# A change to a kernel

A Trainium2 kernel in Tile. Each change is traced through the code before it is run; then its result is given, and at the end why.

## The inputs

From the reference program:

~~~python
kernel_name = 'mk_hybrid_d1_jaxref_r8_52dbc0'
~~~

The reference program's inputs, by name, type and shape:

~~~text
L0_attn_a_x: float32 [4, 1024, 128]
L0_attn_a_Wq: float32 [128, 128]
L0_attn_a_Wk: float32 [128, 128]
L0_attn_a_Wv: float32 [128, 128]
L0_attn_a_Wo: float32 [128, 128]
L0_attn_b_ln_g: float32 [128]
L0_attn_b_ln_b: float32 [128]
L0_attn_b_W_in: float32 [128, 512]
L0_attn_b_conv_w: float32 [256, 4]
L0_attn_b_conv_b: float32 [256]
L0_attn_b_W_xp: float32 [256, 40]
L0_attn_b_W_dt: float32 [8, 256]
L0_attn_b_b_dt: float32 [256]
L0_attn_b_A_log: float32 [256, 16]
L0_attn_b_D_param: float32 [256]
L0_attn_b_W_out: float32 [256, 128]
L0_attn_b_res_scale: float32 [1]
L0_ffn_k0: bool [256, 512]
L0_ffn_k1: bool [512, 512]
L0_ffn_k2: bool [512, 128]
L0_ffn_s0: float32 []
L0_ffn_s1: float32 []
L0_ffn_s2: float32 []
~~~

## The kernel

This version passes the check below. Parts that the changes do not touch are left out, as marked.

~~~python
from contextlib import ExitStack, contextmanager
from itertools import chain
import concourse.bass as bass
import concourse.tile as tile
from concourse import bass_utils, mybir
from concourse._compat import with_exitstack
F32 = mybir.dt.float32
BF16 = mybir.dt.bfloat16
I32 = mybir.dt.int32
U8 = mybir.dt.uint8
F32R = mybir.dt.float32r
AF = mybir.ActivationFunctionType
ALU = mybir.AluOpType
AX = mybir.AxisListType
PSUM = bass.MemoryType.PSUM
P = 128
B, T, C = 4, 1024, 128
NP = B // 2
R = 64
NT = T // R
H, HD = 16, 8
W = 32
# ... lines 23 to 25 left out
FF = 512
E, N, DC, DR = 256, 16, 4, 8
NH = E // P
CH = 512
@with_exitstack
def hybrid_kernel(ctx: ExitStack, tc: tile.TileContext, x, Wq, Wk, Wv, Wo, ln_g, ln_b, W_in, conv_w,
# ... lines 32 to 34 left out
    class InOrder:
        def __init__(self, engine):
            self.engine = engine
# ... lines 38 to 42 left out
    ve, te, sc, gp = (InOrder(e) for e in (nc.vector, nc.tensor, nc.scalar, nc.gpsimd))
    const = ctx.enter_context(tc.tile_pool(name="const", bufs=1))
    xpool = ctx.enter_context(tc.tile_pool(name="xpool", bufs=1))
    small = ctx.enter_context(tc.tile_pool(name="small", bufs=4))
    dram = ctx.enter_context(tc.tile_pool(name="dram", bufs=1, space=bass.MemoryType.DRAM))
    pools = []
    def bank(name):
        return pools[-1].tile([P, CH], F32, tag="ps", name=name)
    @contextmanager
    def banks(n):
        with tc.tile_pool(name=f"psum{len(pools)}", bufs=n, space=PSUM) as pool:
            pools.append(pool)
            yield
            pools.pop()
    xs = []
    for bp in range(NP):
# ... lines 59 to 61 left out
        for bp in range(NP):
# ... lines 63 to 69 left out
    ident = const.tile([P, P], F32, name="ident")
# ... lines 71 to 73 left out
    spread = const.tile([P, N, P], BF16, name="spread")
    def tables():
        with tc.tile_pool(name="setup", bufs=1) as setup:
# ... lines 77 to 104 left out
    def ln_stats(src, name):
        st = small.tile([P, 4, 6], F32, tag="st", name=f"st_{name}")
        mv = small.tile([P, 4, 2], F32, tag="mv", name=f"mv_{name}")
        for i in range(4):
            ve.bn_stats(st[:, i, :], src[:, i, :])
            ve.bn_aggr(mv[:, i, :], st[:, i, :])
        rs = small.tile([P, 4], F32, tag="rs", name=f"rs_{name}")
        gp.tensor_scalar_add(rs, mv[:, :, 1:2].rearrange("p m o -> p (m o)"), EPS)
        gp.tensor_tensor(rs, rs, minus_half, ALU.pow)
        return mv, rs
    def ln_apply(dst, src, stats, name):
        mv, rs = stats
        nm = small.tile([P, 4], F32, tag="nm", name=f"nm_{name}")
        ve.scalar_tensor_tensor(nm, mv[:, :, 0:1].rearrange("p m o -> p (m o)"), -1.0, rs, ALU.mult, ALU.mult)
        for i in range(4):
            sc.activation(dst[:, i, :], src[:, i, :], AF.Identity, bias=nm[:, i : i + 1], scale=rs[:, i : i + 1])
    def attention(actx):
        wp = actx.enter_context(tc.tile_pool(name="attw", bufs=1))
        ap2 = actx.enter_context(tc.tile_pool(name="att2", bufs=2))
# ... lines 124 to 126 left out
        tiles = [(bp, m) for bp in range(NP) for m in range(NT)]
# ... lines 128 to 144 left out
        def weights_in():
            wt = spare("wt")
            for i in range(4):
                te.transpose(wt[:, i * C : (i + 1) * C], wsrc[i], ident)
            sc.copy(wqkv.rearrange("p i c -> p (i c)"), wt[:, : 3 * C])
            sc.copy(woT, wt[:, 3 * C :])
        rs = wp.tile([P, NP, NT], F32, name="rs_a")
        nm = wp.tile([P, NP, NT], F32, name="nm_a")
        def stats(bp, c):
            ms = slice(4 * c, 4 * c + 4)
            st = small.tile([P, 4, 6], F32, tag="sta", name=f"sta{bp}_{c}", bufs=2)
            mv = small.tile([P, 4, 2], F32, tag="mva", name=f"mva{bp}_{c}", bufs=2)
            for i in range(4):
                ve.bn_stats(st[:, i, :], xs[bp][:, 4 * c + i, :])
                ve.bn_aggr(mv[:, i, :], st[:, i, :])
            sd = small.tile([P, 4], F32, tag="sda", name=f"sda{bp}_{c}", bufs=2)
            sc.activation(sd, mv[:, :, 1:2].rearrange("p m o -> p (m o)"), AF.Sqrt, bias=eps_t)
            ve.reciprocal(rs[:, bp, ms], sd)
            ve.scalar_tensor_tensor(
                nm[:, bp, ms], mv[:, :, 0:1].rearrange("p m o -> p (m o)"), -1.0, rs[:, bp, ms], ALU.mult, ALU.mult
            )
        kv = [ap2.tile([P, NT, 2 * C], F32, name=f"kv{bp}", tag="kv") for bp in range(NP)]
        vS = [ap2.tile([P, C, NT], F32, name=f"vS{bp}", tag="vS") for bp in range(NP)]
        prep = {}
        def prep_steps(cc):
            bp, c = divmod(cc, NT // 4)
            xn = ap2.tile([P, 4, C], F32, name=f"xn{cc}", tag="xn")
            for i in range(4):
                m = 4 * c + i
                sc.activation(
                    xn[:, i, :], xs[bp][:, m, :], AF.Identity, bias=nm[:, bp, m : m + 1], scale=rs[:, bp, m : m + 1]
                )
            tp = spare(f"tp{cc}")
            for i in range(4):
                te.transpose(tp[:, i * P : (i + 1) * P], xn[:, i, :], ident)
            yield
            xnT = ap2.tile([P, CH], F32, name=f"xnT{cc}", tag="xnT")
            sc.copy(xnT, tp)
            pq, pk = spare(f"pq{cc}"), spare(f"pk{cc}")
            te.matmul(pq, wqkv[:, 0, :], xnT, start=True, stop=True)
            te.matmul(pk, wqkv[:, 1, :], xnT, start=True, stop=True)
            def project(i):
                pn = spare(f"pn{cc}_{i}")
                te.matmul(
                    pn[:, : 3 * C], xnT[:, i * P : (i + 1) * P], wqkv.rearrange("p i c -> p (i c)"),
# ... lines 190 to 192 left out
            qs = ap2.tile([P, 4, C], F32, name=f"qs{cc}", tag="qs")
            def keep_rows(i, pn):
                m = 4 * c + i
                sc.copy(qs[:, i], pn[:, :C])
                sc.copy(kv[bp][:, m], pn[:, C : 3 * C])
                sc.copy(vS[bp][:, :, m], pn[:, 2 * C : 3 * C])
            yield
            qT = ap3.tile([P, CH], F32, name=f"qT{cc}", tag="qT")
            sc.copy(qT, pq)
            kT = ap2.tile([P, CH], F32, name=f"kT{cc}", tag="kT")
            sc.copy(kT, pk)
            kx = kxs[cc % 2]
            for h in range(H):
                rows = slice(h * HD, (h + 1) * HD)
                nc.sync.dma_start(kx[rows, :, h % HB, :], kT[rows, :].rearrange("p (t x) -> p t x", t=4))
            for i0 in (0, 2):
                pn = project(i0), project(i0 + 1)
                yield
                keep_rows(i0, pn[0])
                keep_rows(i0 + 1, pn[1])
            vd = dram.tile([4, P, C], F32, name=f"vd{cc}")
            nc.sync.dma_start(vd.rearrange("t p c -> p t c"), kv[bp][:, 4 * c : 4 * c + 4, C:])
            vr = ap2.tile([P, 16, C], F32, name=f"vr{cc}", tag="vr")
# ... lines 216 to 220 left out
        S, E, rdens, win, prods, prodv, ew, psum, outs = ({} for _ in range(9))
        def scores(i):
            bp, m = tiles[i]
            qT, kx, _, _ = prep[i // 4]
# ... lines 225 to 227 left out
            for g in range(4):
                rows = slice(g * W, (g + 1) * W)
                for hf in range(2):
                    ch = slice(hf * 64, hf * 64 + 64)
                    heads = slice(hf * HB, (hf + 1) * HB)
                    q = qT[ch, q0 + g * W : q0 + (g + 1) * W]
                    te.matmul(
                        ps[rows, heads, 0, :], q, kx[ch, i % 4, :, g * W : (g + 1) * W], start=True, stop=True
                    )
                    if g % 2:
                        before = kx[ch, i % 4, :, (g - 1) * W : g * W]
                    elif m:
                        before = before_tile[ch, :, (g + 1) * W : (g + 2) * W]
                    else:
                        continue
                    te.matmul(ps[rows, heads, 1, :], q, before, start=True, stop=True)
            S[i] = ap2.tile([P, H, W + NT], F32, name=f"S{i}", tag="S")
            sc.copy(S[i][:, :, :W], ps[:, :, 0, :])
        def product(i):
            bp, m = tiles[i]
            if m:
                prods[i] = ap3.tile([P, NT - 1, C], F32, name=f"prod{i}", tag="prod")
                gp.tensor_tensor(
                    prods[i][:, :m], kv[bp][:, :m, :C],
                    prep[i // 4][2][:, i % 4 : i % 4 + 1, :].to_broadcast([P, m, C]), ALU.mult,
                )
        def softmax_scores(i):
            bp, m = tiles[i]
            n = W + m
            ps, s = psum.pop(("s", i)), S[i]
            if m:
                ve.copy_predicated(
                    s[:, :, :W], prev_mask.unsqueeze(1).to_broadcast([P, H, W]), ps[:, :, 1, :]
                )
                ve.tensor_reduce(
                    s[:, :, W:n].rearrange("p h m -> p m h"),
                    prods.pop(i)[:, :m].rearrange("p m (h d) -> p m h d", h=H), AX.X, ALU.add,
                )
            else:
                for g in range(4):
                    rows = slice(g * W, (g + 1) * W)
                    data = ps[rows, :, 1, :] if g % 2 else neg[rows].unsqueeze(2).to_broadcast([W, H, W])
                    ve.copy_predicated(
                        s[rows, :, :W], prev_mask[rows].unsqueeze(1).to_broadcast([W, H, W]), data
# ... lines 272 to 274 left out
            ve.tensor_tensor(s[:, :, :n], s[:, :, :n], mx.unsqueeze(2).to_broadcast([P, H, n]), ALU.subtract)
        def softmax_exp(i):
            n = W + tiles[i][1]
            E[i] = ap2.tile([P, H, W + NT], F32, name=f"E{i}", tag="E")
            sc.activation(E[i][:, :, :n], S.pop(i)[:, :, :n], AF.Exp, scale=SCALE)
        def softmax_sum(i):
            bp, m = tiles[i]
            n = W + m
            den = small.tile([P, H], F32, name=f"den{i}", tag="den")
            ve.tensor_reduce(den, E[i][:, :, :n], AX.X, ALU.add)
            rdens[i] = small.tile([P, H], F32, name=f"rden{i}", tag="rden")
            ve.reciprocal(rdens[i], den)
        def normalise(i):
            bp, m = tiles[i]
            n = W + m
            rden = rdens.pop(i)
            win[i] = ap2.tile([P, H, W], F32, name=f"ew{i}", tag="ew")
            gp.tensor_tensor(win[i], E[i][:, :, :W], rden.unsqueeze(2).to_broadcast([P, H, W]), ALU.mult)
            if m:
                er = E[i][:, :, W:n]
                gp.tensor_tensor(er, er, rden.unsqueeze(2).to_broadcast([P, H, m]), ALU.mult)
                prodv[i] = ap3.tile([P, C, NT - 1], F32, name=f"prodv{i}", tag="prod")
                gp.tensor_tensor(
                    prodv[i][:, :, :m].rearrange("p (h d) m -> p h d m", h=H),
                    vS[bp][:, :, :m].rearrange("p (h d) m -> p h d m", h=H),
                    er.unsqueeze(2).to_broadcast([P, H, HD, m]), ALU.mult,
                )
            del E[i]
        def weights(i):
            pt = spare(f"pt{i}")
            e = win.pop(i).rearrange("p h k -> p (h k)")
            for j in range(4):
                te.transpose(pt[:, j * P : (j + 1) * P], e[:, j * P : (j + 1) * P], ident)
            pt3 = pt.rearrange("p (a q) -> p a q", q=W)
            eo = ap2.tile([P, 16, W], F32, name=f"eo{i}", tag="eo")
            ve.tensor_tensor(eo, pt3, own_t.unsqueeze(1).to_broadcast([P, 16, W]), ALU.mult)
            ep = ap2.tile([P, 16, W], F32, name=f"ep{i}", tag="ep")
            if long(i):
                ve.tensor_tensor(ep, pt3, prev_t.unsqueeze(1).to_broadcast([P, 16, W]), ALU.mult)
            else:
                sc.copy(ep.rearrange("p a q -> p (a q)"), pt)
            ew[i] = eo, ep
        def long(i):
            return tiles[i][1] >= NT // 2
        def weights_before(i):
            if not long(i):
                eo, ep = ew[i]
                gp.tensor_sub(ep, ep, eo)
        def strided(i):
            bp, m = tiles[i]
            if m:
                outs[i] = ap2.tile([P, C], F32, name=f"or{i}", tag="or")
                ve.tensor_reduce(outs[i], prodv.pop(i)[:, :, :m], AX.X, ALU.add)
        def spread_values(i):
            vr = prep[i // 4][3]
            for a in range(4):
                rows = slice(a * W, (a + 1) * W)
                src = vr[rows, i % 4 * 4 : i % 4 * 4 + 4].rearrange("k g (j a d) -> k (g j) a d", j=4, d=HD)
                dst = vbs[i % 4][rows].rearrange("k g (j a d) -> k (g j) a d", j=4, d=HD)
                sc.copy(dst[:, :, a], src[:, :, a])
        def values(i):
            bp, m = tiles[i]
            eo, ep = (t.rearrange("p (j g) q -> p j g q", g=4) for t in ew.pop(i))
            vb, before = vbs[i % 4], vbs[(i - 1) % 4]
            pa = spare(f"pa{i}").rearrange("p (g j q) -> p g j q", g=4, j=4)
            for g in range(4):
                te.matmul(pa[:, g], vb[:, g], eo[:, :, g], start=g == 0, stop=False, skip_group_check=True)
            for g in range(4):
                if g % 2 or m:
                    te.matmul(
                        pa[:, g], vb[:, g - 1] if g % 2 else before[:, g + 1], ep[:, :, g],
# ... lines 346 to 348 left out
            for j in range(4):
                rows = slice(j * W, (j + 1) * W)
                sc.copy(oT[rows].rearrange("c (g q) -> c g q", g=4), pa[rows, :, j])
            orT = None
            if m:
                pot = spare(f"pot{i}")
                te.transpose(pot[:, :P], outs.pop(i), ident)
                orT = ap2.tile([P, P], F32, name=f"orT{i}", tag="orT")
                sc.copy(orT, pot[:, :P])
            outs[i] = oT, orT
        def project_out(i):
            bp, m = tiles[i]
            oT, orT = outs.pop(i)
            py = outs[i] = spare(f"py{i}")[:, :C]
            te.matmul(py, oT, woT, start=True, stop=orT is None)
            if orT is not None:
                te.matmul(py, orT, woT, start=False, stop=True)
        def residual(i):
            bp, m = tiles[i]
            ve.tensor_add(xs[bp][:, m, :], xs[bp][:, m, :], outs.pop(i))
        LEAD = 6
        preps = {}
        last = len(tiles)
        for i in range(-LEAD, last + 4):
            def at(k, stage):
                if 0 <= i + k < last:
                    stage(i + k)
            cc, step = divmod(i + LEAD, 4)
            if i < 0 and i + LEAD < NT // 4:
                for bp in range(NP):
                    stats(bp, i + LEAD)
# ... lines 380 to 386 left out
            at(-4, residual)
            at(-3, values)
            at(0, softmax_scores)
            at(1, scores)
            if step == 0 and cc < last // 4:
                preps[cc] = prep_steps(cc)
            for k in list(preps):
                next(preps[k], None)
            at(-2, spread_values)
            at(0, softmax_exp)
            at(-2, strided)
            at(-2, weights_before)
    with ExitStack() as actx:
        keep.append(True)
# ... lines 401 to 422 stand in the diff
                if w.may():
                    w.run()
    fw = ctx.enter_context(tc.tile_pool(name="ffnw", bufs=1))
    fx = ctx.enter_context(tc.tile_pool(name="ffnx", bufs=2))
    with tc.tile_pool(name="kload", bufs=1) as kl:
        k0s = kl.tile([P, 2, FF], U8, name="k0s")
        nc.gpsimd.dma_start(k0s, k0.rearrange("(i p) f -> p i f", p=P))
        k1s = kl.tile([P, 4, FF], U8, name="k1s")
        nc.gpsimd.dma_start(k1s, k1.rearrange("(i p) f -> p i f", p=P))
        k2s = kl.tile([P, 4, C], U8, name="k2s")
        nc.gpsimd.dma_start(k2s, k2.rearrange("(i p) f -> p i f", p=P))
        scal = fw.tile([P, 4], F32, name="scal")
        for i, s in enumerate((s0, s1, s2, res_scale)):
            nc.gpsimd.dma_start(scal[:, i : i + 1], s.partition_broadcast(P))
# ... lines 437 to 440 left out
        ve.tensor_sub(sign, sign, below)
        total = fw.tile([P, 1], F32, name="total")
        ve.tensor_mul(below, scal[:, 0:2], sign)
        ve.tensor_scalar_mul(below, below, 2.0)
        ve.tensor_mul(total, below[:, 0:1], below[:, 1:2])
        ve.tensor_mul(total, total, scal[:, 2:3])
        twice = fw.tile([P, 2], F32, name="twice")
        ve.tensor_scalar_mul(twice, sign, 2.0)
        w0 = fw.tile([P, FF], F32R, name="w0")
        diff = kl.tile([P, FF], F32, name="diff")
        ve.tensor_sub(diff, k0s[:, 0], k0s[:, 1])
        ve.tensor_scalar_mul(w0, diff, twice[:, 0:1])
        w1 = fw.tile([P, 4, FF], F32R, name="w1")
# ... lines 454 to 538 stand in the diff
        return t
    g_t, b_t = vec("ln_g", ln_g, 1), vec("ln_b", ln_b, 1)
    cb_t, bdt_t, dp_t = vec("cb", conv_b, NH), vec("bdt", b_dt, NH), vec("dp", D_param, NH)
    w_in = mw.tile([P, 2 * E], F32, name="w_in")
    nc.sync.dma_start(w_in, W_in)
    cw = mw.tile([P, NH, DC], F32, name="cw")
    nc.gpsimd.dma_start(cw, conv_w.rearrange("(h p) k -> p h k", p=P))
    w_xp = mw.tile([P, NH, 6 * N + DR], F32, name="w_xp")
    xp = W_xp.rearrange("(h p) r -> p h r", p=P)
    for i in range(3):
        nc.gpsimd.dma_start(w_xp[:, :, 2 * N * i : 2 * N * (i + 1)], xp[:, :, DR:])
    nc.gpsimd.dma_start(w_xp[:, :, 6 * N :], xp[:, :, :DR])
    w_dt = mw.tile([6 * N + DR, E], F32, name="w_dt")
    nc.gpsimd.dma_start(w_dt[6 * N :, :], W_dt)
    a_t = mw.tile([P, NH, N], F32, name="a_t")
    nc.gpsimd.dma_start(a_t, A_log.rearrange("(h p) n -> p h n", p=P))
    sc.activation(a_t, a_t, AF.Exp)
    ve.tensor_scalar_mul(a_t, a_t, -1.0)
    w_out = mw.tile([P, NH, C], F32, name="w_out")
    nc.sync.dma_start(w_out, W_out.rearrange("(h p) c -> p h c", p=P))
    conv_d = mw.tile([P, NH, DC, P], F32, name="conv_d")
    skip_d = mw.tile([P, NH, P], F32, name="skip_d")
    for h in range(NH):
# ... lines 562 to 821 stand in the diff
        "L0_attn_b_W_out", "L0_attn_b_res_scale", "L0_ffn_k0", "L0_ffn_k1", "L0_ffn_k2",
        "L0_ffn_s0", "L0_ffn_s1", "L0_ffn_s2"]
def kernel(**inputs):
    import numpy as np
    import concourse.bacc as bacc
    nc = bacc.Bacc("TRN2", target_bir_lowering=False, num_devices=1)
    arrays, args = {}, []
    for name in _INS:
        a = np.ascontiguousarray(inputs[name])
        if a.ndim == 0:
            a = a.reshape(1)
        arrays[f"in_{name}_dram"] = a
        args.append(nc.dram_tensor(f"in_{name}_dram", a.shape, mybir.dt.from_np(a.dtype), kind="ExternalInput").ap())
    args.append(nc.dram_tensor("out_0_dram", (B, T, C), F32, kind="ExternalOutput").ap())
# ... lines 836 to 839 left out
~~~

## The check

Each version is built for the chip and then run in the instruction-level simulator with its race detector on. The run must end, and the outputs must be finite and agree with the reference within bounds. A version can fail by a data race, a semaphore race, a deadlock, NaN or inf, wrong values, a read of memory that it has not written, or a refusal by the build. The simulator fills memory that was never written with NaN and refuses most reads of bytes that still belong to an earlier tile. Tile gives a tile its slot at its first write; tiles of one tag take their slots in the order in which the code first writes them, while other ready work may be reordered; a deadlock over slots is found when the kernel is built.

## Change 1, to the kernel above

~~~diff
--- before.py
+++ after.py
@@ -401,22 +401,19 @@
         attention(actx)
         keep.clear()
     class Piece:
-        def __init__(self, banks=0, evict=False, same=False, ready=None):
-            self.banks, self.evict, self.same, self.ready = banks, evict, same, ready
-    FILL, FILL2, EVICT, NEXT, SAME = Piece(1), Piece(2), Piece(evict=True), Piece(), Piece(same=True)
+        def __init__(self, banks=0, us=0.0, evict=False, same=False, ready=None):
+            self.banks, self.us, self.evict, self.same, self.ready = banks, us, evict, same, ready
+    EVICT, NEXT, SAME = Piece(evict=True), Piece(), Piece(same=True)
+    def fill(us, banks=1):
+        return Piece(banks, us)
     class Work:
-        def __init__(self, pieces, length, first, last):
-            self.pieces, self.length, self.first, self.last = pieces, length, first, last
-            self.done, self.turn = 0, None
+        def __init__(self, pieces):
+            self.pieces = pieces
             self.next = next(pieces, None)
         def run(self):
-            if not self.next.evict:
-                self.done += 1
             self.next = next(self.pieces, None)
         def may(self):
             return self.next is not None and (self.next.ready is None or self.next.ready())
-        def due(self, i):
-            return self.done < self.length * (i + 1 - self.first) / (self.last + 1 - self.first)
     def weave(*works):
         while any(w.next for w in works):
             for w in works:
@@ -454,85 +451,82 @@
         ve.tensor_scalar(w1, k1s, twice[:, 1:2], sign[:, 1:2], ALU.mult, ALU.subtract)
         w2 = fw.tile([P, 4, C], F32R, name="w2")
         ve.tensor_scalar(w2, k2s, 2.0, -1.0, ALU.mult, ALU.add)
-    fed = {}
-    MLP_PIECES = (NT // 4) * 10
-    NORM_PIECES = (NT // 4) * 5
-    PRE_PIECES = 2 * 14
-    OUT_PIECES = NT // 4
-    def mlp(bp, tag, store, hp=None):
+    fed = set()
+    CT = NT // 4
+    HALF = CT // 2
+    def mlp(bp, c, tag, split, pool, store=False):
         xt = xs[bp]
-        parts = 1 if hp is None else 2
-        kind = F32 if hp is None else F32R
+        parts = 2 if split else 1
+        kind = F32R if split else F32
         def wt(w):
-            return w.bitcast(F32) if hp is None else w
+            return w if split else w.bitcast(F32)
         def evict(dst, src, relu):
             if relu:
                 sc.activation(dst[:, 0], src, AF.Relu)
             else:
                 sc.copy(dst[:, 0], src)
-            if hp is not None:
+            if split:
                 high = dst[:, 0].bitcast(F32)
                 if relu:
                     ve.scalar_tensor_tensor(dst[:, 1], src, 0.0, high, ALU.max, ALU.subtract)
                 else:
                     ve.tensor_sub(dst[:, 1], src, high)
-        for c in range(NT // 4):
-            u = f"{tag}{bp}_{c}"
-            tiles = xt[:, 4 * c : 4 * c + 4, :]
-            yield NEXT
-            stats = ln_stats(tiles, f"f{u}")
-            yield NEXT
-            xn = fx.tile([P, 4, C], F32, name=f"fxn{u}", tag="fxn")
-            ln_apply(xn, tiles, stats, f"f{u}")
-            yield FILL
-            tp = bank(f"ftp{u}")
+        u = f"{tag}{bp}_{c}"
+        tiles = xt[:, 4 * c : 4 * c + 4, :]
+        yield NEXT
+        stats = ln_stats(tiles, f"f{u}")
+        yield NEXT
+        xn = fx.tile([P, 4, C], F32, name=f"fxn{u}", tag="fxn")
+        ln_apply(xn, tiles, stats, f"f{u}")
+        yield fill(1.2)
+        tp = bank(f"ftp{u}")
+        for i in range(4):
+            te.transpose(tp[:, i * P : (i + 1) * P], xn[:, i, :], ident)
+        yield EVICT
+        xnT = pool.tile([P, 2, CH], kind, name=f"fxnT{u}", tag="fxnT")
+        evict(xnT, tp, False)
+        h1 = pool.tile([P, 4, 2, CH], kind, name=f"h1{u}", tag="h1")
+        h2 = pool.tile([P, 4, CH], F32, name=f"h2{u}", tag="h2")
+        for f0 in (0, 2):
+            yield fill(1.0 if split else 1.8, 2)
+            pf = [bank(f"pf{u}_{f0 + f}") for f in range(2)]
+            for f in range(2):
+                w = wt(w0[:, (f0 + f) * P : (f0 + f + 1) * P])
+                for s in range(parts):
+                    te.matmul(pf[f], w, xnT[:, s], start=s == 0, stop=s == parts - 1)
+            yield EVICT
+            for f in range(2):
+                evict(h1[:, f0 + f], pf[f], True)
+        for f in range(4):
+            yield fill(2.0 if split else 3.5)
+            pg = bank(f"pg{u}_{f}")
             for i in range(4):
-                te.transpose(tp[:, i * P : (i + 1) * P], xn[:, i, :], ident)
+                w = wt(w1[:, i, f * P : (f + 1) * P])
+                for s in range(parts):
+                    te.matmul(pg, w, h1[:, i, s], start=i + s == 0, stop=i == 3 and s == parts - 1)
             yield EVICT
-            xnT = (hp or f2).tile([P, parts, CH], kind, name=f"fxnT{u}", tag="fxnT")
-            evict(xnT, tp, False)
-            h1 = (hp or f1).tile([P, 4, parts, CH], kind, name=f"h1{u}", tag="h1")
-            h2 = (hp or f1).tile([P, 4, parts, CH], kind, name=f"h2{u}", tag="h2")
-            for f0 in (0, 2):
-                yield FILL2
-                pf = [bank(f"pf{u}_{f0 + f}") for f in range(2)]
-                for f in range(2):
-                    w = wt(w0[:, (f0 + f) * P : (f0 + f + 1) * P])
-                    for s in range(parts):
-                        te.matmul(pf[f], w, xnT[:, s], start=s == 0, stop=s == parts - 1)
-                yield EVICT
-                for f in range(2):
-                    evict(h1[:, f0 + f], pf[f], True)
+            sc.activation(h2[:, f], pg, AF.Relu)
+        yield fill(3.9)
+        po = bank(f"pfo{u}")
+        for i in range(4):
             for f in range(4):
-                yield FILL
-                pg = bank(f"pg{u}_{f}")
-                for i in range(4):
-                    w = wt(w1[:, i, f * P : (f + 1) * P])
-                    for s in range(parts):
-                        te.matmul(pg, w, h1[:, i, s], start=i + s == 0, stop=i == 3 and s == parts - 1)
-                yield EVICT
-                evict(h2[:, f], pg, True)
-            yield FILL
-            po = bank(f"pfo{u}")
-            for i in range(4):
-                for f in range(4):
-                    for s in range(parts):
-                        te.matmul(
-                            po[:, i * C : (i + 1) * C], h2[:, f, s, i * P : (i + 1) * P], wt(w2[:, f]),
-                            start=f + s == 0, stop=f == 3 and s == parts - 1,
-                        )
-            yield EVICT
-            xc = tiles.rearrange("p m c -> p (m c)")
-            ve.scalar_tensor_tensor(xc, po, total, xc, ALU.mult, ALU.add)
-            if store:
-                for b2 in range(2):
-                    nc.sync.dma_start(
-                        out[2 * bp + b2].rearrange("(m r) c -> r m c", r=R)[:, 4 * c : 4 * c + 4, :],
-                        xt[b2 * R : (b2 + 1) * R, 4 * c : 4 * c + 4, :],
-                    )
-            fed[tag, bp] = c + 1
+                te.matmul(
+                    po[:, i * C : (i + 1) * C], h2[:, f, i * P : (i + 1) * P], w2[:, f].bitcast(F32),
+                    start=f == 0, stop=f == 3,
+                )
+        yield EVICT
+        xc = tiles.rearrange("p m c -> p (m c)")
+        ve.scalar_tensor_tensor(xc, po, total, xc, ALU.mult, ALU.add)
+        if store:
+            for b2 in range(2):
+                nc.sync.dma_start(
+                    out[2 * bp + b2].rearrange("(m r) c -> r m c", r=R)[:, 4 * c : 4 * c + 4, :],
+                    xt[b2 * R : (b2 + 1) * R, 4 * c : 4 * c + 4, :],
+                )
+        fed.add((tag, bp, c))
     mw = ctx.enter_context(tc.tile_pool(name="mamw", bufs=1))
-    mn = ctx.enter_context(tc.tile_pool(name="mamn", bufs=1))
+    mn = ctx.enter_context(tc.tile_pool(name="mamn", bufs=2))
+    f1 = ctx.enter_context(tc.tile_pool(name="ffn1", bufs=1))
     def vec(name, src, n):
         t = mw.tile([P, n], F32, name=name)
         nc.gpsimd.dma_start(t, src.rearrange("(h p) -> p h", p=P))
@@ -562,260 +556,298 @@
         for k in range(DC):
             gp.tensor_scalar_mul(conv_d[:, h, k], ident, cw[:, h, k : k + 1])
         gp.tensor_scalar_mul(skip_d[:, h], ident, dp_t[:, h : h + 1])
-    def mamba_norm(bp):
-        xnT = mn.tile([P, 2, T], F32, name=f"mxnT{bp}", tag="mxnT")
-        mamba_in[bp] = xnT
-        for c in range(NT // 4):
-            u = f"{bp}_{c}"
-            tiles = xs[bp][:, 4 * c : 4 * c + 4, :]
-            yield Piece(ready=lambda c=c: fed.get(("a", bp), 0) > c)
-            stats = ln_stats(tiles, f"z{u}")
+    tails = [mw.tile([P, NH, DC - 1], F32, name=f"tail{b2}") for b2 in range(2)]
+    carry = [mw.tile([P, NH, N], F32, name=f"carry{b2}") for b2 in range(2)]
+    parts_in_order = [(b, f) for bp in range(NP) for f in range(2) for b in (2 * bp, 2 * bp + 1)]
+    order_of = {k: i for i, k in enumerate(parts_in_order)}
+    PAIRS = N // 2
+    units = [(b, f, h, j) for b, f in parts_in_order for h in range(NH) for j in range(PAIRS)]
+    PER = NH * PAIRS
+    mamba_in, mamba_pre, prepared = {}, {}, set()
+    now = [0]
+    def mamba_norm(bp, c):
+        u = f"{bp}_{c}"
+        f = c // HALF
+        tiles = xs[bp][:, 4 * c : 4 * c + 4, :]
+        before = order_of[2 * bp, f] - 4
+        yield Piece(
+            ready=lambda: ("a", bp, c) in fed and (before < 0 or parts_in_order[before + 1] in prepared)
+        )
+        stats = ln_stats(tiles, f"z{u}")
+        yield NEXT
+        z = fx.tile([P, 4, C], F32, name=f"z{u}", tag="z")
+        ln_apply(z, tiles, stats, f"z{u}")
+        gp.tensor_add(tiles, tiles, z)
+        yield NEXT
+        stats = ln_stats(z, f"n{u}")
+        yield NEXT
+        xn = fx.tile([P, 4, C], F32, name=f"mxn{u}", tag="fxn")
+        ln_apply(xn, z, stats, f"n{u}")
+        if c % HALF == 0:
+            mamba_in[bp, f] = mn.tile([P, 2, CH], F32, name=f"mxnT{bp}_{f}", tag="mxnT")
+        yield fill(1.2)
+        tp = bank(f"mtp{u}")
+        for i in range(4):
+            te.transpose(tp[:, i * P : (i + 1) * P], xn[:, i, :], ident)
+        yield EVICT
+        t0 = c % HALF * 4 * R
+        ve.tensor_scalar(
+            mamba_in[bp, f][:, :, t0 : t0 + 4 * R].rearrange("p b (m r) -> p m b r", r=R),
+            tp.rearrange("p (m b r) -> p m b r", b=2, r=R), g_t, b_t, ALU.mult, ALU.add,
+        )
+        fed.add(("n", bp, c))
+    def mamba_pre_half(b, f):
+        bp, b2, k = b // 2, b % 2, order_of[b, f]
+        yield Piece(
+            ready=lambda: all(("n", bp, c) in fed for c in range(f * HALF, (f + 1) * HALF))
+            and (k < 2 or now[0] >= (k - 1) * PER + 3)
+            and (k < 3 or ("o", *parts_in_order[k - 3]) in fed),
+            same=True,
+        )
+        v = f"{b}_{f}"
+        xnT = mamba_in[bp, f][:, b2, :]
+        u = m1.tile([P, NH, CH + DC - 1], F32, name=f"u{v}", tag="zu")
+        gate = m2.tile([P, NH, CH], F32, name=f"gate{v}", tag="gate", bufs=3)
+        u2 = m2.tile([P, NH, CH], F32, name=f"u2{v}", tag="u2")
+        dt = m2.tile([P, NH, CH], F32, name=f"dt{v}", tag="dt")
+        du = m2.tile([P, NH, CH], F32, name=f"du{v}", tag="du")
+        bc = m2.tile([6 * N, CH], BF16, name=f"bc{v}", tag="bc")
+        bd = dram.tile([N, CH], F32, name=f"bd{v}")
+        dtl = m1.tile([6 * N + DR, CH], F32, name=f"dtl{v}", tag="dtl")
+        mamba_pre[b, f] = gate, u2, dt, du, bc, bd
+        if f:
+            gp.tensor_copy(u[:, :, : DC - 1], tails[b2])
+        else:
+            gp.memset(u[:, :, : DC - 1], 0.0)
+        yield fill(1.8, 2)
+        pu = [bank(f"pu{v}_{h}") for h in range(NH)]
+        for h in range(NH):
+            te.matmul(pu[h], w_in[:, h * P : (h + 1) * P], xnT, start=True, stop=True)
+        yield EVICT
+        for h in range(NH):
+            sc.copy(u[:, h, DC - 1 :], pu[h])
+        if f == 0:
+            gp.tensor_copy(tails[b2], u[:, :, CH:])
+        yield fill(1.8, 2)
+        pz = [bank(f"pz{v}_{h}") for h in range(NH)]
+        for h in range(NH):
+            te.matmul(pz[h], w_in[:, E + h * P : E + (h + 1) * P], xnT, start=True, stop=True)
+        yield EVICT
+        for h in range(NH):
+            sc.activation(gate[:, h], pz[h], AF.Silu)
+        for h in range(NH):
+            yield fill(3.5)
+            pc = bank(f"pc{v}_{h}")
+            for k in range(DC):
+                te.matmul(pc, conv_d[:, h, k], u[:, h, k : k + CH], start=k == 0, stop=k == DC - 1)
+            yield EVICT
+            sc.activation(u2[:, h], pc, AF.Silu, bias=cb_t[:, h : h + 1])
+        yield fill(1.8)
+        px = bank(f"px{v}")
+        for h in range(NH):
+            te.matmul(px[: 6 * N + DR], w_xp[:, h], u2[:, h], start=h == 0, stop=h == NH - 1)
+        yield EVICT
+        sc.copy(bc, px[: 6 * N])
+        sc.copy(dtl[6 * N :], px[6 * N : 6 * N + DR])
+        sc.copy(dtl[:N], px[:N])
+        nc.sync.dma_start(bd, dtl[:N])
+        res = m1.tile([P, CH], F32, name=f"res{v}", tag="res")
+        ve.tensor_sub(res[: 4 * N], px[: 4 * N], bc[: 4 * N])
+        yield SAME
+        ve.tensor_copy(bc[: 4 * N], res[: 4 * N])
+        ve.tensor_sub(res[: 2 * N], res[: 2 * N], bc[: 2 * N])
+        ve.tensor_copy(bc[: 2 * N], res[: 2 * N])
+        yield fill(1.8, 2)
+        pd = [bank(f"pd{v}_{h}") for h in range(NH)]
+        for h in range(NH):
+            te.matmul(pd[h], w_dt[6 * N :, h * P : (h + 1) * P], dtl[6 * N :], start=True, stop=True)
+        yield EVICT
+        e = m1.tile([P, NH, CH], F32, name=f"e{v}", tag="e")
+        for h in range(NH):
+            sc.activation(e[:, h], pd[h], AF.Abs, bias=bdt_t[:, h : h + 1])
+            ve.tensor_scalar(dt[:, h], pd[h], bdt_t[:, h : h + 1], 0.0, ALU.add, ALU.max)
+        sc.activation(e, e, AF.Exp, scale=-1.0)
+        yield NEXT
+        w = m1.tile([P, NH, CH], F32, name=f"w{v}", tag="w")
+        ve.tensor_scalar_add(w, e, 1.0)
+        flat = [t.rearrange("p h t -> p (h t)") for t in (e, w)]
+        ve.scalar_tensor_tensor(flat[0], flat[1], 1.0, flat[0], ALU.subtract, ALU.subtract)
+        yield NEXT
+        sc.activation(w, w, AF.Ln)
+        for h in range(NH):
             yield NEXT
-            z = fx.tile([P, 4, C], F32, name=f"z{u}", tag="z")
-            ln_apply(z, tiles, stats, f"z{u}")
-            gp.tensor_add(tiles, tiles, z)
+            gp.tensor_sub(w[:, h], w[:, h], e[:, h])
+            gp.tensor_add(dt[:, h], dt[:, h], w[:, h])
             yield NEXT
-            stats = ln_stats(z, f"n{u}")
-            yield NEXT
-            xn = fx.tile([P, 4, C], F32, name=f"mxn{u}", tag="fxn")
-            ln_apply(xn, z, stats, f"n{u}")
-            yield FILL
-            tp = bank(f"mtp{u}")
+            gp.tensor_mul(du[:, h], dt[:, h], u2[:, h])
+        prepared.add((b, f))
+    def mamba_out(b, f):
+        yield Piece(ready=lambda: ("g", b, f) in fed, same=True)
+        xt, gate = xs[b // 2], mamba_pre[b, f][0]
+        rows = slice((b % 2) * R, (b % 2 + 1) * R)
+        for q in range(HALF):
+            yield fill(2.2)
+            po = bank(f"pmo{b}_{f}{q}")
             for i in range(4):
-                te.transpose(tp[:, i * P : (i + 1) * P], xn[:, i, :], ident)
-            yield EVICT
-            ve.tensor_scalar(
-                xnT[:, :, c * 4 * R : (c + 1) * 4 * R].rearrange("p b (m r) -> p m b r", r=R),
-                tp.rearrange("p (m b r) -> p m b r", b=2, r=R), g_t, b_t, ALU.mult, ALU.add,
-            )
-            fed["n", bp] = c + 1
-    chunks = [slice(c * CH, (c + 1) * CH) for c in range(T // CH)]
-    mamba_in, mamba_pre, prepared = {}, {}, set()
-    def mamba_pre_batch(b):
-        yield Piece(ready=lambda: fed.get(("n", b // 2), 0) >= NT // 8, same=True)
-        xnT = mamba_in[b // 2][:, b % 2, :]
-        u = m1.tile([P, NH, T + DC - 1], F32, name=f"u{b}", tag="zu")
-        gate = m2.tile([P, NH, T], F32, name=f"gate{b}", tag="gate")
-        u2 = [m2.tile([P, T], F32, name=f"u2{b}_{h}", tag="u2", bufs=3) for h in range(NH)]
-        dt = m2.tile([P, NH, T], F32, name=f"dt{b}", tag="dt")
-        du = m2.tile([P, NH, T], F32, name=f"du{b}", tag="du")
-        bc = m2.tile([6 * N, T], BF16, name=f"bc{b}", tag="bc")
-        bd = dram.tile([N, T], F32, name=f"bd{b}")
-        dtl = m1.tile([6 * N + DR, T], F32, name=f"dtl{b}", tag="dtl")
-        mamba_pre[b] = gate, u2, dt, du, bc, bd
-        gp.memset(u[:, :, : DC - 1], 0.0)
-        for c, cols in enumerate(chunks):
-            yield Piece(2, ready=lambda c=c: fed.get(("n", b // 2), 0) >= (c + 1) * NT // 8)
-            pu = [bank(f"pu{b}_{h}{c}") for h in range(NH)]
-            for h in range(NH):
-                te.matmul(pu[h], w_in[:, h * P : (h + 1) * P], xnT[:, cols], start=True, stop=True)
-            yield EVICT
-            for h in range(NH):
-                sc.copy(u[:, h, DC - 1 + c * CH : DC - 1 + (c + 1) * CH], pu[h])
-            yield FILL2
-            pz = [bank(f"pz{b}_{h}{c}") for h in range(NH)]
-            for h in range(NH):
-                te.matmul(pz[h], w_in[:, E + h * P : E + (h + 1) * P], xnT[:, cols], start=True, stop=True)
-            yield EVICT
-            for h in range(NH):
-                sc.activation(gate[:, h, cols], pz[h], AF.Silu)
-            for h in range(NH):
-                yield FILL
-                pc = bank(f"pc{b}_{h}{c}")
-                for k in range(DC):
-                    te.matmul(
-                        pc, conv_d[:, h, k], u[:, h, k + c * CH : k + (c + 1) * CH], start=k == 0, stop=k == DC - 1
-                    )
-                yield EVICT
-                sc.activation(u2[h][:, cols], pc, AF.Silu, bias=cb_t[:, h : h + 1])
-            yield FILL
-            px = bank(f"px{b}_{c}")
-            for h in range(NH):
-                te.matmul(px[: 6 * N + DR], w_xp[:, h], u2[h][:, cols], start=h == 0, stop=h == NH - 1)
-            yield EVICT
-            sc.copy(bc[:, cols], px[: 6 * N])
-            sc.copy(dtl[6 * N :, cols], px[6 * N : 6 * N + DR])
-            sc.copy(dtl[:N, cols], px[:N])
-            nc.sync.dma_start(bd[:, cols], dtl[:N, cols])
-            res = m1.tile([P, CH], F32, name=f"res{b}_{c}", tag="res")
-            ve.tensor_sub(res[: 4 * N], px[: 4 * N], bc[: 4 * N, cols])
-            yield SAME
-            ve.tensor_copy(bc[: 4 * N, cols], res[: 4 * N])
-            ve.tensor_sub(res[: 2 * N], res[: 2 * N], bc[: 2 * N, cols])
-            ve.tensor_copy(bc[: 2 * N, cols], res[: 2 * N])
-            yield FILL2
-            pd = [bank(f"pd{b}_{h}{c}") for h in range(NH)]
-            for h in range(NH):
-                te.matmul(
-                    pd[h], w_dt[6 * N :, h * P : (h + 1) * P], dtl[6 * N :, cols], start=True, stop=True
-                )
-            yield EVICT
-            e = m1.tile([P, NH, CH], F32, name=f"e{b}_{c}", tag="e")
-            for h in range(NH):
-                sc.activation(e[:, h], pd[h], AF.Abs, bias=bdt_t[:, h : h + 1])
-                ve.tensor_scalar(dt[:, h, cols], pd[h], bdt_t[:, h : h + 1], 0.0, ALU.add, ALU.max)
-            sc.activation(e, e, AF.Exp, scale=-1.0)
-            yield NEXT
-            w = m1.tile([P, NH, CH], F32, name=f"w{b}_{c}", tag="w")
-            ve.tensor_scalar_add(w, e, 1.0)
-            flat = [t.rearrange("p h t -> p (h t)") for t in (e, w)]
-            ve.scalar_tensor_tensor(flat[0], flat[1], 1.0, flat[0], ALU.subtract, ALU.subtract)
-            yield NEXT
-            sc.activation(w, w, AF.Ln)
-            for h in range(NH):
-                yield NEXT
-                gp.tensor_sub(w[:, h], w[:, h], e[:, h])
-                gp.tensor_add(dt[:, h, cols], dt[:, h, cols], w[:, h])
-                yield NEXT
-                gp.tensor_mul(du[:, h, cols], dt[:, h, cols], u2[h][:, cols])
-        prepared.add(b)
-    def mamba_out(b):
-        xt, gate = xs[b // 2], mamba_pre[b][0]
-        rows = slice((b % 2) * R, (b % 2 + 1) * R)
-        for q in range(NT // 4):
-            yield FILL
-            po = bank(f"pmo{b}_{q}")
-            for i in range(4):
-                m = 4 * q + i
+                t0 = (4 * q + i) * R
                 for h in range(NH):
                     te.matmul(
-                        po[rows, i * C : (i + 1) * C], gate[:, h, m * R : (m + 1) * R], w_out[:, h],
+                        po[rows, i * C : (i + 1) * C], gate[:, h, t0 : t0 + R], w_out[:, h],
                         start=h == 0, stop=h == NH - 1,
                     )
             yield EVICT
-            xc = xt[rows, 4 * q : 4 * q + 4, :].rearrange("p m c -> p (m c)")
+            c = f * HALF + q
+            xc = xt[rows, 4 * c : 4 * c + 4, :].rearrange("p m c -> p (m c)")
             ve.scalar_tensor_tensor(xc, po[rows, :], scal[rows, 3:4], xc, ALU.mult, ALU.add)
-            fed["o", b] = q + 1
-    states = [(b, h, n) for b in range(B) for h in range(NH) for n in range(N)]
-    PER = NH * N
+        fed.add(("o", b, f))
     def scans(wide, other, ready):
         bss, dbs, das, hss, pcs = {}, {}, {}, {}, {}
         py = {}
+        last = len(units) - 1
         def load_b(i):
-            if i < len(states):
-                b, _, n = states[i]
-                ready(b)
-                bss[i] = m2.tile([P, T], F32, name=f"bs{i}", tag="bs", bufs=3)
-                nc.sync.dma_start(bss[i], mamba_pre[b][5][n, :].partition_broadcast(P))
+            if i <= last:
+                b, f, _, j = units[i]
+                ready(b, f)
+                bss[i] = m2.tile([P, 2, CH], F32, name=f"bs{i}", tag="bs", bufs=3)
+                nc.sync.dma_start(bss[i], mamba_pre[b, f][5][2 * j : 2 * j + 2, :].partition_broadcast(P))
         def drive(i):
-            if i < len(states):
-                b, h, n = states[i]
-                dbs[i] = m2.tile([P, T], F32, name=f"db{i}", tag="db", bufs=3)
-                gp.tensor_tensor(dbs[i], mamba_pre[b][3][:, h], bss.pop(i), ALU.mult)
-        def decay(i):
-            if i < len(states):
-                b, h, n = states[i]
-                das[i] = wide.tile([P, T], F32, name=f"da{i}", tag="da")
-                sc.activation(das[i], mamba_pre[b][2][:, h], AF.Exp, scale=a_t[:, h, n : n + 1])
-        def pair(i):
-            if 0 <= i < len(states):
-                gp.tensor_add(hss[i + 1], hss[i + 1], hss.pop(i))
+            if i <= last:
+                b, f, h, _ = units[i]
+                dbs[i] = m2.tile([P, 2, CH], F32, name=f"db{i}", tag="db", bufs=3)
+                gp.tensor_tensor(
+                    dbs[i], mamba_pre[b, f][3][:, h].unsqueeze(1).to_broadcast([P, 2, CH]), bss.pop(i), ALU.mult
+                )
+        def decay(i, k):
+            if i <= last:
+                b, f, h, j = units[i]
+                n = 2 * j + k
+                das[i, k] = wide.tile([P, CH], F32, name=f"da{i}_{k}", tag="da", bufs=2)
+                sc.activation(das[i, k], mamba_pre[b, f][2][:, h], AF.Exp, scale=a_t[:, h, n : n + 1])
+        def fold(i):
+            if 0 <= i <= last:
+                gp.tensor_add(hss[i][:, 0], hss[i][:, 0], hss[i][:, 1])
         def total(i):
-            if i < 0:
+            if not 0 <= i <= last:
                 return
-            b, h, n = states[i]
-            if n == 1:
-                py[b, h] = wide.tile([P, T], F32, name=f"pys{b}_{h}", tag="pys")
-                for cols in chunks:
-                    te.matmul(py[b, h][:, cols], skip_d[:, h], mamba_pre[b][1][h][:, cols], start=True, stop=False)
-            hs = hss.pop(i)
-            for cols in chunks:
-                te.matmul(py[b, h][:, cols], ident, hs[:, cols], start=False, stop=n == N - 1)
+            b, f, h, j = units[i]
+            if j == 0:
+                py[b, f, h] = wide.tile([P, CH], F32, name=f"pys{b}_{f}{h}", tag="pys")
+                te.matmul(py[b, f, h], skip_d[:, h], mamba_pre[b, f][1][:, h], start=True, stop=False)
+            te.matmul(py[b, f, h], ident, hss.pop(i)[:, 0], start=False, stop=j == PAIRS - 1)
         def gated(i):
-            if i >= 0 and states[i][2] == N - 1:
-                b, h, _ = states[i]
-                gate = mamba_pre[b][0]
-                ve.tensor_mul(gate[:, h], gate[:, h], py.pop((b, h)))
+            if not 0 <= i <= last:
+                return
+            b, f, h, j = units[i]
+            if j == PAIRS - 1:
+                gate = mamba_pre[b, f][0]
+                ve.tensor_mul(gate[:, h], gate[:, h], py.pop((b, f, h)))
+                if h == NH - 1:
+                    fed.add(("g", b, f))
         for i in range(3):
             load_b(i)
         for i in range(2):
             drive(i)
-        decay(0)
-        for i, (b, h, n) in enumerate(states):
+        for k in range(2):
+            decay(0, k)
+        for i, (b, f, h, j) in enumerate(units):
+            now[0] = i
             load_b(i + 3)
             drive(i + 2)
-            if n % 2 == 0:
-                pair(i - 2)
-            hss[i] = m2.tile([P, T], F32, name=f"hs{i}", tag="hs", bufs=4)
-            ve.tensor_tensor_scan(hss[i], das.pop(i), dbs.pop(i), 0.0, ALU.mult, ALU.add)
-            pc = wide.tile([P, T], F32, name=f"pcc{i}", tag="pcc")
-            for cols in chunks:
-                te.matmul(pc[:, cols], spread[: 6 * N, n, :], mamba_pre[b][4][:, cols], start=True, stop=True)
-            if n % 2:
-                total(i - 2)
-            other(i, False)
-            decay(i + 1)
-            ve.tensor_tensor(hss[i], hss[i], pc, ALU.mult)
-            gated(i - 2)
-            other(i, True)
-        pair(len(states) - 2)
-        total(len(states) - 1)
-        gated(len(states) - 1)
+            fold(i - 1)
+            hs = hss[i] = m2.tile([P, 2, CH], F32, name=f"hs{i}", tag="hs", bufs=4)
+            db = dbs.pop(i)
+            for k in range(2):
+                n = 2 * j + k
+                first = carry[b % 2][:, h, n : n + 1] if f else 0.0
+                ve.tensor_tensor_scan(hs[:, k], das.pop((i, k)), db[:, k], first, ALU.mult, ALU.add)
+            if f == 0:
+                ve.tensor_copy(carry[b % 2][:, h, 2 * j : 2 * j + 2].unsqueeze(2), hs[:, :, CH - 1 :])
+            pc = wide.tile([P, 2, CH], F32, name=f"pcc{i}", tag="pcc")
+            for k in range(2):
+                te.matmul(
+                    pc[:, k], spread[: 6 * N, 2 * j + k, :], mamba_pre[b, f][4], start=True, stop=True
+                )
+            evictions()
+            for k in range(2):
+                decay(i + 1, k)
+            pieces(0.5)
+            ve.tensor_tensor(hs, hs, pc, ALU.mult)
+            gated(i - 3)
+            total(i - 2)
+            evictions()
+            pieces(0.5)
+        fold(last)
+        for i in (last - 1, last):
+            gated(i - 1)
+            total(i)
+        gated(last)
+    SPARE = 3
+    RATE = 3.0
     works = []
+    owed = [0.0]
     def evictions():
         for w in works:
             while w.next is not None and w.next.evict:
                 w.run()
-    def pieces(i, paced=True):
-        banks_left = 2
+    def pieces(share, forced=False):
+        owed[0] = min(owed[0] + share * RATE, RATE)
+        left = SPARE
         for w in works:
             moved = False
-            while w.may() and not w.next.evict and w.next.banks <= banks_left and not (paced and not w.due(i)):
-                if moved and not w.next.same:
+            while w.may() and not w.next.evict and w.next.banks <= left:
+                if (moved and not w.next.same) or (w.next.us and owed[0] <= 0 and not forced):
                     break
-                banks_left -= w.next.banks
+                left -= w.next.banks
+                owed[0] -= w.next.us
                 w.run()
                 moved = True
-        works[:] = [w for w in works if w.next is not None]
-    def ready(b):
-        while b not in prepared:
+    def ready(b, f):
+        while (b, f) not in prepared:
             evictions()
-            pieces(0, paced=False)
-    def other(i, late):
-        if not late:
-            evictions()
-            return
-        b, h, n = states[i]
-        if h == 0 and n == 1 and b:
-            works.insert(0, Work(mamba_out(b - 1), OUT_PIECES, i, i + 3))
-            if b == 2:
-                works.extend([
-                    Work(mamba_pre_batch(3), PRE_PIECES, i, 3 * PER - 6),
-                    Work(late_mlp(), MLP_PIECES, i + 4, 4 * PER - 2),
-                ])
-        pieces(i)
-    def late_mlp():
-        yield Piece(ready=lambda: fed.get(("o", 1), 0) == NT // 4, same=True)
-        yield from mlp(0, "b", True)
-    with banks(8), tc.tile_pool(name="half", bufs=2) as hp:
-        first = Work(mlp(0, "a", False, hp), 0, 0, 0)
-        norm = Work(mamba_norm(0), 0, 0, 0)
-        weave(first, norm)
+            pieces(0.0, forced=True)
+    def stream(*kinds):
+        for k in kinds:
+            yield from k
+    def late(bp, c, split, pool=f1):
+        f = c // HALF
+        yield Piece(ready=lambda: all(("o", b, f) in fed for b in (2 * bp, 2 * bp + 1)), same=True)
+        yield from mlp(bp, c, "b", split, pool, True)
     work = ExitStack()
     m1 = work.enter_context(tc.tile_pool(name="mam1", bufs=1))
     m2 = work.enter_context(tc.tile_pool(name="mam2", bufs=2))
-    f1 = work.enter_context(tc.tile_pool(name="ffn1", bufs=1))
-    f2 = work.enter_context(tc.tile_pool(name="ffn2", bufs=2))
+    first_half = range(HALF)
+    second_half = range(HALF, CT)
     with banks(8):
-        weave(Work(mamba_pre_batch(0), 0, 0, 0))
-    with banks(2), tc.tile_pool(name="wide", bufs=1, space=PSUM) as wide:
+        weave(
+            Work(stream(*(mlp(0, c, "a", True, f1) for c in first_half))),
+            Work(stream(*(mamba_norm(0, c) for c in first_half))),
+            Work(mamba_pre_half(*parts_in_order[0])),
+        )
+    with banks(SPARE), tc.tile_pool(name="wide", bufs=1, space=PSUM) as wide:
         keep.append(True)
         works.extend([
-            Work(mamba_pre_batch(1), PRE_PIECES, 0, PER - 6),
-            Work(mlp(1, "a", False), MLP_PIECES, 0, PER + 8),
-            Work(mamba_norm(1), NORM_PIECES, -1, 0),
-            Work(mamba_pre_batch(2), PRE_PIECES, PER - 2, 2 * PER - 5),
+            Work(stream(*(mamba_pre_half(*k) for k in parts_in_order[1:]))),
+            Work(stream(*(mamba_norm(0, c) for c in second_half), *(mamba_norm(1, c) for c in range(CT)))),
+            Work(stream(*(mamba_out(*k) for k in parts_in_order[:-1]))),
+            Work(stream(
+                *(mlp(0, c, "a", True, f1) for c in second_half),
+                *(mlp(1, c, "a", False, f1) for c in first_half),
+                late(0, 0, False),
+                *(mlp(1, c, "a", False, f1) for c in second_half),
+                *(late(0, c, False) for c in range(1, CT)),
+                *(late(1, c, True) for c in first_half),
+            )),
         ])
-        scans(wide, other, ready)
-        while works:
+        scans(wide, None, ready)
+        while any(w.next for w in works):
             evictions()
-            pieces(0, paced=False)
+            pieces(0.0, forced=True)
         keep.clear()
     with banks(8):
-        weave(Work(mamba_out(B - 1), 0, 0, 0))
-    work.close()
-    with banks(8), tc.tile_pool(name="half", bufs=2) as hp:
-        weave(Work(mlp(1, "b", True, hp), 0, 0, 0))
+        weave(Work(mamba_out(*parts_in_order[-1])))
+        work.close()
+        with tc.tile_pool(name="ffn_last", bufs=HALF) as pool:
+            weave(*(Work(late(1, c, True, pool)) for c in second_half))
 _INS = ["L0_attn_a_x", "L0_attn_a_Wq", "L0_attn_a_Wk", "L0_attn_a_Wv", "L0_attn_a_Wo",
         "L0_attn_b_ln_g", "L0_attn_b_ln_b", "L0_attn_b_W_in", "L0_attn_b_conv_w", "L0_attn_b_conv_b",
         "L0_attn_b_W_xp", "L0_attn_b_W_dt", "L0_attn_b_b_dt", "L0_attn_b_A_log", "L0_attn_b_D_param",
~~~

### Trace

1. Hunks in order.
 - `Piece`/`Work`: adds `us`, drops `due` pacing; `fill(us, banks)` replaces FILL/FILL2.
 - `mlp`: now one chunk per generator. `xnT` is [P,2,CH], `h1` [P,4,2,CH], `h2` [P,4,CH] F32, from a passed pool. `fed` becomes a set.
 - Pools: `mn` bufs=2, new `f1` in `ctx`.
 - Mamba: works on half sequences of CH=512, with new `tails` and `carry`; `mamba_norm`, `mamba_pre_half` and `mamba_out` go per chunk or half.
 - `scans`: units are pairs of states; `wide` holds da (bufs=2), pys and pcc.
 - Driver: SPARE=3 banks, streams, a `late` stage, and `work.close()` inside `banks(8)`.

2. Constants. NT=16, CT=4, HALF=2, PAIRS=8, PER=16, and there are 8*2*8=128 units. `parts_in_order` is (0,0),(1,0),(0,1),(1,1),(2,0),(3,0),(2,1),(3,1). A half is 2 chunks * 4 tiles * 64 rows = 512 = CH, so `t0 : t0 + 4 * R` ends at 512 and fits `mxnT`.

3. PSUM count. da [P,CH] F32 is one bank, bufs=2 gives 2; pys is 1; pcc [P,2,CH] is 2; SPARE is 3. The sum is 8 banks of 8. Each `pc[:, k]` matmul stays in its own bank, and every output is 512 fp32 wide at most.

4. Can `ps` run out of slots in code order? `pieces` spends at most `left = SPARE` = 3 banks, and every fill is followed directly by `yield EVICT`. The unit loop calls `evictions()` before each `pieces(0.5)`, and `ready` begins its loop with it too. Each evict segment reads its banks completely; px is last read by `ve.tensor_sub(res[: 4 * N], px[: 4 * N], ...)` ahead of `yield SAME`. So three slots suffice. In the first weave three works hold at most 1 or 2 banks each, at most 5 of 8.

5. Scan pipeline, first trips. Before the loop: bs 0,1,2 loaded, db 0,1 driven, da (0,0),(0,1) written. At i=0: load 3 takes the slot freed by drive(0); drive(2) fills the third db slot; the scans consume da (0,k) and db 0; pc 0; decay(1,k) takes the two da slots just read; multiply. At i=1, fold(0) follows multiply 0. At i=2, total(0) allocates pys and reads `hss.pop(0)[:, 0]`, folded at i=1. At most three hs are live, of four slots.

6. Turn of h, middle trip. Unit 7 has j=7. At i=9 total(7) stops the group. At i=10 `gated(i - 3)` reads py, and `total(8)`, printed after it, opens the next pys in the single slot. The release precedes the new first write in code, so no cycle arises.

7. Last trip, i=127: fold(126), gated(124), total(125). After the loop: fold(127), gated(125), total(126), gated(126), total(127), gated(127). Each total occurs once, the last having j=7 and `stop` true. The key ("g",3,1) is added.

8. Is the state carried correctly? For f=0, `ve.tensor_copy(carry..., hs[:, :, CH - 1 :])` stands before `ve.tensor_tensor(hs, hs, pc, ...)`, so it saves raw state, shapes [P,2,1] both. For f=1 the scan starts from `carry[b % 2][:, h, n : n + 1]`. b=0 f=1 (part 2) reads before b=2 f=0 (part 4) rewrites. The initial scalar is a [P,1] SBUF operand starting at partition 0, like db. Nothing unwritten is read.

9. Convolution tails. u has CH+3 columns; column 3+t holds input t, so `u[:, :, CH:]` holds inputs 509..511, the three needed next. f=1 copies them to columns 0..2; f=0 zeroes those. The f=0 part always comes earlier in the pre stream. This closes at the copy.

10. Do the two-slot tiles u2, dt, du, bc deadlock under kept order? Part k needs part k-2 released. The last uses of part k-2 lie in units below (k-1)*16: bc and the scan at (k-1)*16-1, the u2 skip matmul at (k-2)*16+10. The gate `now[0] >= (k - 1) * PER + 3` is later than all. The gate tile has 3 slots and waits for ("o", part k-3), after which its matmuls are all issued.

11. Can `ready` spin for ever? Part k is demanded at i=16k-3, which meets the time guard. For k=3 (i=45) ("o",0,0) needs g of part 0, added when i=18. For k=7 (i=109) g of part 4 was added at i=82. Norms of bp=1 f=0 wait for part 1 prepared, those of f=1 for part 3; that also makes the two `mxnT` slots free. `late(0, 0)` stands before mlp(1,2): it needs outputs of parts 0 and 1, available after i=34, whereas part 6 is demanded at i=93. The drain loop has all g but part 7's output is excluded by `[:-1]`; late(1,0) and late(1,1) need parts 4 and 5 only. It ends.

12. Do xs updates overlap wrongly? Norm waits for ("a",bp,c); out follows g, hence prepared, hence norm; late waits for both batches' "o". `c = f * HALF + q` with `t0` up to 448+64 addresses gate and xs consistently. Rows 0..63 or 64..127 agree between po, scal and xc.

13. mlp operands. In split mode w and xnT/h1 are both F32R; otherwise w is bitcast to F32 and the tiles are F32 with part 0 only read. h2 is F32 against `w2[:, f].bitcast(F32)`, with start at f==0 and stop at f==3. Both choices are legal and no less precise than the removed split h2.

14. Shared tags. fxn has 2 slots with one live tile per stream of mlp and norm, two streams. In the last weave two mlp works take two. f1 single slots serve one stream at a time; `ffn_last` has two of each for two works. `tails` and `carry` name two tiles without a tag in bufs=1; is the second blocked? `vec` makes many live tiles through one variable `t`, told apart by name only, in this same pool, so distinct names mean distinct slots.

15. Space. m1+m2 fall: m2 is about 12+8+8+8+2+12+12+16=78 KiB against 104 before, m1 about 16. f1 is 4+16+8=28 KiB against 20 for f1 and f2. The net is smaller. At the end `ffn_last` takes 56 KiB after m1/m2 are closed.

16. `work.close()` runs with the later PSUM pool still open. The closed pools are SBUF, and they are the newest SBUF pools, since f1 is in `ctx` and older. The order holds within each memory; whether the builder wants one order over both is not shown by a printed line. The last mamba_out reads gate in code before the close.

17. Weighing. No fault was established. The riskiest new access is the two-slot reuse in `mamba_pre_half`, closed by the `now[0] >= (k - 1) * PER + 3` condition; next is the carry read, closed by the copy preceding the multiply. What remains is the pool close order and the builder's acceptance of the scan's initial operand. The forecast is that the version will pass.

Verdict before the run: it passes the check (chance of passing: 79 in 100).

### Result

The version passed the check. It also gave the right result on a Trainium2 chip.

## Why change 1 passed

A near version deadlocked:

~~~text
DeadlockException: Deadlock detected!
Tile fxnTb1_3_7978 (needed by I-7979, InstTensorCopy from kernel.py::40) is waiting for a slot of tag 'fxnT' of pool 'ffn1' (bufs=1); all of that tag's slots are held by fxnTb1_2_7973.
If the tiles on a line above must be live at the same time, raise bufs= for their tag or give some of them another tag.
  line 868, in kernel: with tile.TileContext(nc) as tc:
~~~

From that version to this one:

~~~diff
--- before.py
+++ after.py
@@ -474,4 +474,5 @@
         u = f"{tag}{bp}_{c}"
         tiles = xt[:, 4 * c : 4 * c + 4, :]
+        yield NEXT
         stats = ln_stats(tiles, f"f{u}")
         yield NEXT
@@ -772,12 +773,12 @@
             pieces(0.5)
             ve.tensor_tensor(hs, hs, pc, ALU.mult)
+            gated(i - 3)
             total(i - 2)
-            gated(i - 3)
             evictions()
             pieces(0.5)
         fold(last)
         for i in (last - 1, last):
+            gated(i - 1)
             total(i)
-            gated(i - 1)
         gated(last)
     SPARE = 3
@@ -808,12 +809,11 @@
         for k in kinds:
             yield from k
-    def late(bp, c, split):
+    def late(bp, c, split, pool=f1):
         f = c // HALF
         yield Piece(ready=lambda: all(("o", b, f) in fed for b in (2 * bp, 2 * bp + 1)), same=True)
-        yield from mlp(bp, c, "b", split, f1, bp == 1)
-    def late_mlp_store(bp, c, split):
-        yield from late(bp, c, split)
-    m1 = ctx.enter_context(tc.tile_pool(name="mam1", bufs=1))
-    m2 = ctx.enter_context(tc.tile_pool(name="mam2", bufs=2))
+        yield from mlp(bp, c, "b", split, pool, True)
+    work = ExitStack()
+    m1 = work.enter_context(tc.tile_pool(name="mam1", bufs=1))
+    m2 = work.enter_context(tc.tile_pool(name="mam2", bufs=2))
     first_half = range(HALF)
     second_half = range(HALF, CT)
@@ -833,7 +833,7 @@
                 *(mlp(0, c, "a", True, f1) for c in second_half),
                 *(mlp(1, c, "a", False, f1) for c in first_half),
-                *(late(0, c, False) for c in first_half),
+                late(0, 0, False),
                 *(mlp(1, c, "a", False, f1) for c in second_half),
-                *(late(0, c, False) for c in second_half),
+                *(late(0, c, False) for c in range(1, CT)),
                 *(late(1, c, True) for c in first_half),
             )),
@@ -845,8 +845,8 @@
         keep.clear()
     with banks(8):
-        weave(
-            Work(mamba_out(*parts_in_order[-1])),
-            *(Work(late(1, c, True)) for c in second_half),
-        )
+        weave(Work(mamba_out(*parts_in_order[-1])))
+        work.close()
+        with tc.tile_pool(name="ffn_last", bufs=HALF) as pool:
+            weave(*(Work(late(1, c, True, pool)) for c in second_half))
 _INS = ["L0_attn_a_x", "L0_attn_a_Wq", "L0_attn_a_Wk", "L0_attn_a_Wv", "L0_attn_a_Wo",
         "L0_attn_b_ln_g", "L0_attn_b_ln_b", "L0_attn_b_W_in", "L0_attn_b_conv_w", "L0_attn_b_conv_b",
~~~

The easiest place to break was the final weave, where chunks 2 and 3 of `bp=1` run as two separate works. Each takes `fxnT`, `h1` and `h2`. What keeps it right is `tc.tile_pool(name="ffn_last", bufs=HALF)`, passed through `late(1, c, True, pool)`: HALF is 2, so each work has its own slot of every tag.

The near version passed `f1`, with bufs=1, to both. Its message names `fxnTb1_3_7978` waiting on the one slot held by `fxnTb1_2_7973`.

The rule, from the check's text and the message, is that a tile takes its slot at its first write, in code order. The likely cycle follows from taking turns. In one round of `weave` chunk 2 and then chunk 3 evict into `fxnT`, before either issues a `pf` pair. After chunk 2's first pair comes chunk 3's first pair, and only later chunk 2's second pair, the last reader of the held tile. The `pf` tiles all share the PSUM tag `ps`, whose tiles are first written in code order, so that reader stands behind matmuls that need the waiting tile. `InOrder`'s body is left out, so this link is inferred.

Two slots per tag need room: `ffn_last` costs 56 KiB, and `work.close()` first gives back about 94 KiB of `mam1` and `mam2`.

The trace in hindsight. Step 14 decided it, with "`ffn_last` has two of each for two works", though in one clause and without the interleaving that one slot would break; step 17 ranked other accesses higher. One false step: step 9, "The f=0 part always comes earlier in the pre stream". Part (0,0) is not in that stream, which is `parts_in_order[1:]`; it runs in the opening `banks(8)` weave, still before (0,1). The 78, 104, 28 and 56 KiB of step 15 and the trips of steps 5 to 7 recount correctly. Steps 6 and 10 rest on kept order, whose code in `InOrder` is left out. The pass settles the doubt of step 16 over pool closing order and that of step 17 over the scan's initial operand.

To carry over. When a change runs two generators of the same stage in one weave, check for every tag they share that bufs covers both, because one work's second batch of reads can be issued behind the other work's first write.
